# A change to a kernel

A Trainium2 kernel in raw Bass. Each change is traced through the code before it is run; then its result is given, and at the end why.

## The inputs

The reference program's inputs, by name, type and shape:

~~~text
x: float32 [4, 1024, 512]
ctx_1024: float32 [4, 64, 512]
fside_Bx16xSxS2_0: float32 [4, 16, 1024, 64]
L0_xattn_wq: float32 [512, 1024]
L0_xattn_bq: float32 [1024]
L0_xattn_wk: float32 [512, 1024]
L0_xattn_bk: float32 [1024]
L0_xattn_wv: float32 [512, 1024]
L0_xattn_bv: float32 [1024]
L0_xattn_wo: float32 [1024, 512]
L0_xattn_bo: float32 [512]
L0_xattn_ln_g: float32 [512]
L0_xattn_ln_b: float32 [512]
L1_xattn_ln1_g: float32 [512]
L1_xattn_ln1_b: float32 [512]
L1_xattn_ln2_g: float32 [512]
L1_xattn_ln2_b: float32 [512]
L1_xattn_ln3_g: float32 [512]
L1_xattn_ln3_b: float32 [512]
L1_xattn_a1_wq: float32 [512, 512]
L1_xattn_a1_wk: float32 [512, 512]
L1_xattn_a1_wv: float32 [512, 512]
L1_xattn_a1_wo: float32 [512, 512]
L1_xattn_a1_bo: float32 [512]
L1_xattn_a2_wq: float32 [512, 512]
L1_xattn_a2_wk: float32 [512, 512]
L1_xattn_a2_wv: float32 [512, 512]
L1_xattn_a2_wo: float32 [512, 512]
L1_xattn_a2_bo: float32 [512]
L1_xattn_ff_w1: float32 [512, 4096]
L1_xattn_ff_b1: float32 [4096]
L1_xattn_ff_w2: float32 [2048, 512]
L1_xattn_ff_b2: float32 [512]
L1_xattn_d_q1: float32 [1]
L1_xattn_d_k1: float32 [1]
L1_xattn_d_v1: float32 [1]
L1_xattn_d_w1: float32 [1]
L1_xattn_d_q2: float32 [1]
L1_xattn_d_k2: float32 [1]
L1_xattn_d_v2: float32 [1]
L1_xattn_d_w2: float32 [1]
~~~

## The kernel

This version passes the check below. Parts that the changes do not touch are left out, as marked.

~~~python
from contextlib import ExitStack
import concourse.bass as bass
from concourse import mybir
F32 = mybir.dt.float32
F32R = mybir.dt.float32r
BF16 = mybir.dt.bfloat16
FP16 = mybir.dt.float16
ALU = mybir.AluOpType
ACT = mybir.ActivationFunctionType
AX = mybir.AxisListType.X
P = 128
B, S, D = 4, 1024, 512
SC = 64
# ... lines 14 to 16 left out
NC = S // CH
NT = CH // P
# ... lines 19 to 32 left out
F_ORDER = ("g0", "a0", "g1", "d0", "a1", "g2", "d1", "a2", "g3", "d2", "a3", "d3")
F_STEPS = [(g[0], int(g[1]), i) for g in F_ORDER for i in range(4)]
F_AT = {step: k for k, step in enumerate(F_STEPS)}
NF = len(F_STEPS)
PIECES = 2 * len(F_ORDER)
F_RING = 3
PIECE_END = [4 * (v // 2) + (3 if F_ORDER[v // 2][0] == "d" else 2 * (v % 2) + 1) for v in range(PIECES)]
LAG_T = 5
# ... lines 41 to 44 left out
class Plan:
    def __init__(self, ends, late=range(0)):
        self.ends = ends
        self.late = late
def host_quarters(in_A, in_S, m_slots):
# ... lines 50 to 56 left out
    for s in range(M_SLOTS):
        ends.append(first + 4 * in_S + 4 * sum(1 for m in m_slots if m <= s))
    assert ends[-1] == 4 * NF
    return Plan(ends, range(start, start + S_SLOTS))
FROM_S = host_quarters(0, 28, [s for s in range(M_SLOTS) if s not in (16, 21)])
FROM_A = host_quarters(8, 18, (0, 1, 2, 3, 4, 6, 10, 11, 12, 13, 15, 16, 18, 20))
ALONE = Plan([4 * (k + 1) for k in range(NF)])
def begins_in_A(n):
    return n % NC == NC - 1 and n < CHUNKS - 1
def host_plan(n):
    return FROM_A if begins_in_A(n) else FROM_S
def steps_ending(plan, i):
# ... lines 69 to 81 stand in the diff
        for v in range(PIECES):
            if begins_in_A(n):
# ... lines 84 to 90 stand in the diff
def block_order():
    order, slot = [], {}
    for b in range(B):
        first = [(NC * b + c, name) for c in range(NC) for name in ("M0", "N0", "M1", "N1", "q1", "k1", "v1")]
        later = [(NC * b + c, name) for c in range(NC) for name in ("o1", "q2", "o2")]
        for i, key in enumerate(first):
            slot[key] = (1, 0, 2)[i % 3]
        for key in later:
            slot[key] = 1 if key[1] == "q2" else 0
        order += first + later
    nth, count = {}, [0] * 3
    for key in order:
        count[slot[key]] += 1
        nth[key] = count[slot[key]]
    return order, slot, nth
# ... lines 106 to 112 stand in the diff
        return B * int(name[1]) + n // NC
    if name[0] == "N":
        return 8 + B * int(name[1]) + n // NC
    return KEPT[name]
def occupant_before(key):
    same = [k for k in BLOCKS[:BLOCKS.index(key)] if SLOT[k] == SLOT[key]]
    return same[-1] if same else None
def bank_fills():
# ... lines 121 to 127 left out
    for b in range(B):
# ... lines 129 to 137 left out
        for n in range(NC * b, NC * b + NC):
# ... lines 139 to 141 left out
            fills += [("o1", n, t, t % 2) for t in range(NT)]
            fills += [("h2T", n, k, 2 + k) for k in range(KT)]
            fills += [("q2", n, m, m) for m in range(HG)]
            for t in range(NT):
                fills += [("s2", n, t, (4, 2)[t % 2]), ("p2T", n, t, 0), ("a2", n, t, 1)]
            fills += [("o2", n, t, (4, 5, 2, 3)[t]) for t in range(NT)]
# ... lines 148 to 150 left out
    place, count = {}, [0] * 8
    for *key, bank in fills:
        place[tuple(key)] = (bank, count[bank])
        count[bank] += 1
# ... lines 155 to 158 left out
SPLITS = ["k0a", "k0b", "v0a", "v0b", "o0a", "o0b", "k2", "v2", "q1", "k1", "v1"]
RAWS = ["k0a", "k0b", "q0a", "q0b", "v0a", "v0b", "o0a", "o0b", "k2", "v2", "q1", "k1", "v1"]
# ... lines 161 to 165 left out
    def __init__(self, sem, keys, by=1):
        self.sem = sem
        self.value = {key: by * (n + 1) for n, key in enumerate(keys)}
    def at(self, key):
        return self.value[key]
def build(nc, a, out):
    ctx = ExitStack()
    with ctx:
        def sb(name, shape, dt=F32):
            return ctx.enter_context(nc.sbuf_tensor(name, shape, dt))
        def sem(name):
            return ctx.enter_context(nc.semaphore(name))
        def signal(name, keys, by=1):
            return Signal(sem(name), keys, by)
        def scope(items):
            with ExitStack() as s:
                return [s.enter_context(nc.sbuf_tensor(n, sh, dt)) for n, sh, dt in items]
        def dram(name, shape, dt=F32):
            return nc.dram_tensor(name, shape, dt, kind="Internal").ap()
        kept = dram("kept", (22, 2, P, 2048))
        pieces = dram("pieces", (PIECES, 2, P, 1024))
# ... lines 187 to 189 left out
        rows = {n: sb(f"row_{n}", [P, a[n].shape[0]]) for n in
                ("L0_xattn_bo", "L0_xattn_ln_g", "L0_xattn_ln_b", "L1_xattn_a1_bo", "L1_xattn_a2_bo", "L1_xattn_ff_b2")}
        cols = {n: sb(f"col_{n}", [P, a[n].shape[0] // P]) for n in
# ... lines 193 to 220 left out
        (raw0, raw1, ps_hi0, ps_hi1, ps_lo0, ps_lo1, ctx_sb, ctxT_hi, ctxT_lo, k0_hi, k0_lo, v0_hi, v0_lo, bq_hi, bq_lo,
         wq_hi, wq_lo, st_hi0, st_hi1, st_lo0, st_lo1, crow_all, k2q, v2q, pq0, pq1) = scope(
# ... lines 223 to 225 left out
            + [(f"{n}0_{part}", [P, PAIRS, B * SC], F32R) for n in "kv" for part in ("hi", "lo")]
            + [(f"bq_{part}", [P, PAIRS, P], F32R) for part in ("hi", "lo")]
            + [(f"wq_{part}", [P, PAIRS, D], F32R) for part in ("hi", "lo")]
# ... lines 229 to 235 left out
        fourth = scope([("fw_hi3", [P, 1024], F32R), ("fw_lo3", [P, 1024], F32R)])
# ... lines 237 to 241 left out
        h3_hi = sb("h3_hi", [P, KT, CH], F32R)
        h3_lo = sb("h3_lo", [P, KT, CH], F32R)
        w0_hi = sb("w0_hi", [P, 4, 512], F32R)
        w0_lo = sb("w0_lo", [P, 4, 512], F32R)
        (prep_raw, prep_hi, prep_lo) = scope([("prep_raw", [P, 4, 512], F32), ("prep_hi", [P, 4, 512], F32R),
                                              ("prep_lo", [P, 4, 512], F32R)])
        u_hi = sb("u_hi", [P, 4, CH], F32R)
        u_lo = sb("u_lo", [P, 4, CH], F32R)
# ... lines 250 to 255 stand in the diff
        fw_hi.append(fourth[0])
        fw_lo.append(fourth[1])
        (_, w1_hi, w1_lo) = scope([("pad_w1", [P, 28 * 256], F32), ("w1_hi", [P, 4, 512], F32R), ("w1_lo", [P, 4, 512], F32R)])
        (z,) = scope([("z", [P, NT, D], F32)])
        bufs = scope([(f"e0_{i}", [P, 8, SC], F32) for i in range(4)]
                     + [("p0_hi0", [P, CH], F32R), ("p0_hi1", [P, CH], F32R), ("p0_lo0", [P, CH], F32R), ("p0_lo1", [P, CH], F32R)]
                     + [(f"fbias{i}", [P, 8, SC], F32) for i in range(3)] + [("crow", [P, H * SC], F32)])
        e0, p0_hi, p0_lo, fbias, crow = bufs[0:4], bufs[4:6], bufs[6:8], bufs[8:11], bufs[11]
        (_, qt0, qt1) = scope([("pad_qt", [P, NT, D], F32), ("qt0", [P, CH], F32), ("qt1", [P, CH], F32)])
        qt = [qt0, qt1]
        NE, NH = 5, 3
        bufs = scope([(f"e1_{i}", [P, S], F32) for i in range(NE)] + [(f"w1b_{i}", [P, S], FP16) for i in range(NH)]
                     + [(f"w1T_{i}", [P, KEYT, P], BF16) for i in range(8)] + [("q1_turned", [P, HG, CH], BF16)])
        e1, w1b, w1T, q1_turned = bufs[:NE], bufs[NE:NE + NH], bufs[NE + NH:-1], bufs[-1]
        bufs = scope([(f"e2_{i}", [P, H, SC], F32) for i in range(NT)] + [("q2T", [P, HG, CH], BF16)]
# ... lines 271 to 286 left out
        shifted = signal("shifted", [("k0", q) for q in range(4)] + [("v0", q) for q in range(4)])
        ctxT_hi_done = signal("ctxT_hi_done", range(2))
        wq_hi_done = signal("wq_hi_done", range(PAIRS))
        st_hi_done = signal("st_hi_done", [g + (i,) for g in GROUPS for i in range(4)])
        group_stored = [sem(f"group_stored{i}") for i in range(2)]
        small_stored = signal("small_stored", ["crow", "k2s", "v2s"], 16)
        kv2_rounded = signal("kv2_rounded", [("k2", 0), ("k2", 1), ("v2", 0), ("v2", 1)])
        prep_loaded = signal("prep_loaded", PREP, 16)
# ... lines 295 to 300 stand in the diff
        f_loaded = [sem(f"f_loaded{i}") for i in range(F_RING + 1)]
        fbias_loaded = [sem(f"fbias_loaded{i}") for i in range(3)]
        batch_loaded = signal("batch_loaded", range(B), 7 * 16)
        q1_turned_loaded = signal("q1_turned_loaded", range(CHUNKS), 32)
        p0_used = signal("p0_used", [(n, i) for n in chunks for i in range(NT)])
        w1T_used = signal("w1T_used", [(n, g) for n in chunks for g in range(UNITS // 4) if g % 4 < 3])
        xhi_done = signal("xhi_done", [(n, k) for n in chunks for k in range(KT)])
        fbias_ready = signal("fbias_ready", [(n, i) for n in chunks for i in range(STEPS0)])
# ... lines 309 to 314 left out
        norms = [(j, n, t) for ns in batches for part in ((0, 1), (2, 3)) for n in ns
                 for js in ((part,) if part[0] == 0 else ((2,), (3,))) for t in range(NT) for j in js]
        var_ready = signal("var_ready", norms)
        rstd_ready = signal("rstd_ready", norms)
        z_keys = [(j, n, t) for ns in batches for part in ((1,), (2, 3)) for n in ns for j in part for t in range(NT)]
        z_ready = signal("z_ready", z_keys)
        bias_added = signal("bias_added", [key for ns in batches for part in (("bo",), ("a1_bo", "a2_bo", "ff_b2"))
                                           for n in ns for key in [(row, n) for row in part]])
# ... lines 323 to 326 left out
        rounded = signal("rounded", [key for ns in batches for keys in (
            [[(kind, n, m) for kind in ("q1", "k1", "v1") for m in range(4)] for n in ns],
            [[("q2", n, m) for m in range(4)] for n in ns]) for ks in keys for key in ks])
# ... lines 330 to 347 left out
        def wait_filled(eng, key):
            i, n = FILL[key]
            eng.wait_ge(filled[i], n + 1)
        def wait_emptied(eng, key):
            i, n = FILL[key]
            eng.wait_ge(emptied[i], n + 1)
        def wait_block(eng, key):
            eng.wait_ge(w_loaded[SLOT[key]], 32 * NTH[key])
        def wait_block_used(eng, key):
            n, name = key
            if name == "N0":
                eng.wait_ge(p0_used.sem, p0_used.at((n, NT - 1)))
            else:
# ... lines 361 to 372 stand in the diff
            return first_in_S(n) + S_SLOTS
        def xs(n, t):
            return x[:, n % 3 * NT + t, :]
        def by_batch(bank_ap):
            return bank_ap.rearrange("p (m b s) -> p b m s", m=2, b=B)
        def of_head(rows_ap, q, h):
            return rows_ap.rearrange("p b (m h s) -> p b m h s", h=2, s=SC)[:, :, 2 * q:2 * q + 2, h, :]
        block = ctx.enter_context(nc.Block())
        SOURCE = {"k0a": ("L0_xattn_wk", 0, 0), "k0b": ("L0_xattn_wk", 0, 512), "v0a": ("L0_xattn_wv", 0, 0),
                  "v0b": ("L0_xattn_wv", 0, 512), "q0a": ("L0_xattn_wq", 0, 0), "q0b": ("L0_xattn_wq", 0, 512),
                  "o0a": ("L0_xattn_wo", 0, 0), "o0b": ("L0_xattn_wo", 512, 0), "q1": ("L1_xattn_a1_wq", 0, 0),
                  "k1": ("L1_xattn_a1_wk", 0, 0), "v1": ("L1_xattn_a1_wv", 0, 0), "o1": ("L1_xattn_a1_wo", 0, 0),
                  "q2": ("L1_xattn_a2_wq", 0, 0), "k2": ("L1_xattn_a2_wk", 0, 0), "v2": ("L1_xattn_a2_wv", 0, 0),
                  "o2": ("L1_xattn_a2_wo", 0, 0)}
        for j in range(4):
            SOURCE[f"a{j}"] = ("L1_xattn_ff_w1", 0, 512 * j)
            SOURCE[f"g{j}"] = ("L1_xattn_ff_w1", 0, FF + 512 * j)
            SOURCE[f"d{j}"] = ("L1_xattn_ff_w2", 512 * j, 0)
        def source(name):
            w, row, col = SOURCE[name]
            return a[w][row:row + 512, col:col + 512].rearrange("(k p) n -> p k n", p=P)
        def flat(t):
            return t[:].bitcast(F32).rearrange("p k n -> p (k n)")
        @block.sync
        def _(sp):
            def load_raw(name):
                r = RAWS.index(name)
                if r >= 2:
                    last = RAWS[r - 2]
                    if last in SPLITS:
                        sp.wait_ge(split_done.sem, split_done.at(last))
                    else:
                        wait_filled(sp, ("wqT", 3 if last == "q0a" else 7))
                sp.dma_start(raw[r % 2][:], source(name)).then_inc(raw_loaded[r % 2].sem, 16)
            def keep_split(name):
                i = SPLITS.index(name) % 2
                sp.wait_ge(split_done.sem, split_done.at(name))
                sp.dma_start(kept[KEPT[name], 0], flat(ps_hi[i])).then_inc(split_kept.sem, 16)
                sp.dma_start(kept[KEPT[name], 1], flat(ps_lo[i])).then_inc(split_kept.sem, 16)
            def store_rows_M(half, j):
                g = GROUPS.index(("M", half, j))
                wait_emptied(sp, ("M", half, j, 1, 1))
                for part, st in enumerate((st_hi, st_lo)):
                    sp.dma_start(kept[B * half:B * half + B, part, :, 512 * j:512 * j + 512].rearrange("b p n -> p b n"),
                                 st[g % 2][:].bitcast(F32)).then_inc(group_stored[g % 2], 16)
            def store_rows_N(m):
                g = GROUPS.index(("N", m))
                wait_emptied(sp, ("N", m, 1, 1))
                r = 8 + B * (m // 4)
                for part, st in enumerate((st_hi, st_lo)):
                    for h in range(2):
                        for odd in range(2):
                            dst = kept[r:r + B, part, 64 * h:64 * h + 64, 512 * (m % 4):512 * (m % 4) + 512]
                            sp.dma_start(dst.rearrange("(g o) p n -> o p g n", o=2)[odd],
# ... lines 427 to 460 left out
            def load_block(key):
                n, name = key
                last = occupant_before(key)
                if last is not None:
                    wait_block_used(sp, last)
                if name == "q2":
                    wait_filled(sp, ("a1", n, HG - 1))
                if SLOT[key] == 2 and n >= NC:
                    wait_filled(sp, ("f", NC * (n // NC) - 2, NF - 1))
                if name in PREP:
                    wait_prep_kept(sp, name)
                s = SLOT[key]
                sp.dma_start(flat(w_hi[s]), kept[kept_row(key), 0]).then_inc(w_loaded[s], 16)
                sp.dma_start(flat(w_lo[s]), kept[kept_row(key), 1]).then_inc(w_loaded[s], 16)
            def load_piece(n, v):
                r = PIECE_SLOT[n, v]
# ... lines 477 to 488 stand in the diff
                        if PIECE_END[v] == k and after is not None:
                            if not (begins_in_A(after[0]) and after[1] in (0, 8, 9)):
                                load_piece(*after)
            def load_x(n):
                i = n % 3
                if n >= 3:
                    sp.wait_ge(out_stored[i].sem, out_stored[i].at(n - 3))
                b, c = divmod(n, NC)
# ... lines 497 to 511 left out
            def load_batch(b):
# ... lines 513 to 517 left out
                                 ).then_inc(batch_loaded.sem, 16)
                for h in range(2):
                    src = v2s[b * SC:b * SC + SC, :].rearrange("s (m h d) -> h s m d", h=2, d=DH)[h]
                    sp.dma_start(v2[64 * h:64 * h + 64, :, DH * h:DH * h + DH], src).then_inc(batch_loaded.sem, 16)
            def load_prep(name):
                p = PREP.index(name)
                if p > 0:
                    sp.wait_ge(prep_lo_done.sem, prep_lo_done.at(PREP[p - 1]))
                sp.dma_start(prep_raw[:], source(name)).then_inc(prep_loaded.sem, 16)
# ... lines 527 to 540 stand in the diff
                    load_batch(b)
                    load_x(n)
                for i in range(3):
                    load_fbias(n, i)
                if n == 0:
                    load_block((0, "M0"))
                    load_block((0, "N0"))
                    load_block((0, "M1"))
# ... lines 549 to 571 stand in the diff
                if c == 0:
                    load_block((n + 1, "M0"))
                    load_block((n + 1, "N0"))
                    load_block((n + 1, "M1"))
                elif n > NC:
# ... lines 577 to 584 stand in the diff
                    turn_queries(n - 1)
            def turn_queries(n):
                for h in range(2):
                    sp.dma_start(q1_turned[64 * h:64 * h + 64, :, :], q1[n % NC][64 - 64 * h:128 - 64 * h, :, :]
                                 ).then_inc(q1_turned_loaded.sem, 16)
# ... lines 590 to 599 stand in the diff
            def middle(n):
                last_of_batch = n % NC == NC - 1
                if n == 0:
                    for v in range(F_RING):
                        load_piece(0, v)
                for s in range(M_SLOTS):
                    if n >= 1:
# ... lines 607 to 612 stand in the diff
                        wait_block_used(sp, (n, "q2"))
                        turn_queries(n + 1)
                    if s == 10 and last_of_batch and n + 1 < CHUNKS:
                        load_block((n + 1, "M0"))
                    if s == 18 and n + 1 < CHUNKS:
                        if last_of_batch:
                            load_block((n + 1, "N0"))
                if n >= 1:
                    store_out(n - 1)
# ... lines 622 to 641 left out
        def _(pool):
# ... lines 643 to 647 left out
            for i, name in enumerate(SPLITS):
                pool.wait_ge(split_hi_done.sem, split_hi_done.at(name))
                r = RAWS.index(name) % 2
                pool.tensor_tensor(ps_lo[i % 2][:], raw[r][:], ps_hi[i % 2][:].bitcast(F32), ALU.subtract
                                   ).then_inc(split_done.sem, 1)
            def prep_low(name):
                pool.wait_ge(prep_hi_done.sem, prep_hi_done.at(name))
                pool.tensor_tensor(prep_lo[:], prep_raw[:], prep_hi[:].bitcast(F32), ALU.subtract
                                   ).then_inc(prep_lo_done.sem, 1)
# ... lines 657 to 659 left out
            def add_bias(n, bias):
                xc = x[:, n % 3 * NT:n % 3 * NT + NT, :]
                row = rows[bias][:].rearrange("p (o d) -> p o d", o=1).broadcast_to((P, NT, D))
                pool.tensor_tensor(xc, xc, row, ALU.add).then_inc(bias_added.sem, 1)
            def cross(n):
# ... lines 665 to 671 left out
                for i in range(STEPS0 + 2):
                    if i < STEPS0:
                        number = n * STEPS0 + i
                        half = i // NT
                        pool.wait_ge(fbias_loaded[number % 3], 16 * (number // 3 + 1))
                        f = fbias[number % 3][:].rearrange("p h s -> p (h s)")
                        pool.tensor_tensor(f, f, crow[:, 512 * half:512 * half + 512], ALU.add).then_inc(fbias_ready.sem, 1)
                    m = i - 2
                    if m >= 0:
                        pool.wait_ge(sum0_ready.sem, sum0_ready.at((n, m)))
                        pool.sem_inc(waits_over, 1)
# ... lines 683 to 690 stand in the diff
                    rsqrt(0, n, t)
                    rsqrt(1, n, t)
                    host(A_TAIL + t)
# ... lines 694 to 701 stand in the diff
                    wait_filled(pool, ("p1T", n, u - NH))
# ... lines 703 to 709 stand in the diff
                        pool.wait_ge(u_hi_done.sem, u_hi_done.at((n, j, m)))
                        pool.tensor_tensor(u_lo[:, m, :], gate[:, m, :], u_hi[:, m, :].bitcast(F32), ALU.subtract
                                           ).then_inc(u_lo_done.sem, 1)
            def self_attention(n):
                for s in range(S_SLOTS):
                    u = s - 2
# ... lines 716 to 723 stand in the diff
                        feed(n - 1, host_plan(n - 1), first_in_S(n) + s)
            def middle(n):
                def host(s):
                    if n >= 1:
# ... lines 728 to 733 stand in the diff
                        pool.wait_ge(z_ready.sem, z_ready.at((2, n, NT - 1)))
                        add_bias(n, "L1_xattn_a2_bo")
                for s in range(2 * NT):
                    host(2 * NT + 2 + s)
                    t = s - 1
                    if 0 <= t < NT:
                        pool.wait_ge(sum2_ready.sem, sum2_ready.at((n, t)))
                        pool.sem_inc(waits_over, 1)
# ... lines 742 to 766 left out
        def _(act):
# ... lines 768 to 779 left out
            def split_high(name):
                i, r = SPLITS.index(name), RAWS.index(name)
                act.wait_ge(raw_loaded[r % 2].sem, raw_loaded[r % 2].at(name))
                if i >= 2:
                    last = SPLITS[i - 2]
                    if last in SPLIT_END:
                        wait_filled(act, SPLIT_END[last])
                    else:
                        act.wait_ge(split_kept.sem, split_kept.at(last))
                act.activation(ps_hi[i % 2][:], raw[r % 2][:], ACT.Copy).then_inc(split_hi_done.sem, 1)
            def shift_pairs(kind, q, hi, bias, factor):
                key = (kind, q)
                wait_filled(act, key)
                for m in (2 * q, 2 * q + 1):
                    part = bank(bank_of(key))[:, 256 * (m % 2):256 * (m % 2) + 256]
                    act.activation(hi[:, m, :], part, ACT.Identity, bias=bias[:, m:m + 1], scale=factor)
                    ins = act.activation(part, part, ACT.Identity, bias=bias[:, m:m + 1], scale=factor)
                ins.then_inc(shifted.sem, 1)
            def high_rows_M(half, j):
                g = GROUPS.index(("M", half, j))
                if g >= 2:
                    wait_group_stored(act, g - 2)
                for i in range(4):
                    key = ("M", half, j, i // 2, i % 2)
                    wait_filled(act, key)
                    act.activation(of_head(st_hi[g % 2][:], i // 2, i % 2), by_batch(bank(bank_of(key))), ACT.Copy
                                   ).then_inc(st_hi_done.sem, 1)
            def high_rows_N(m):
                g = GROUPS.index(("N", m))
                wait_group_stored(act, g - 2)
                for pair in range(2):
                    for h in range(2):
                        key = ("N", m, pair, h)
                        wait_filled(act, key)
                        act.activation(st_hi[g % 2][:, 2 * h + pair, :], bank(bank_of(key)), ACT.Copy).then_inc(st_hi_done.sem, 1)
# ... lines 815 to 822 left out
            for i in range(2):
                wait_filled(act, ("ctxT", i))
                act.activation(ctxT_hi[:, 2 * i:2 * i + 2, :], bank(bank_of(("ctxT", i))).rearrange("p (k t) -> p k t", k=2),
                               ACT.Copy).then_inc(ctxT_hi_done.sem, 1)
# ... lines 827 to 829 left out
            for m in range(PAIRS):
                wait_filled(act, ("wqT", m))
                act.activation(wq_hi[:, m, :], bank(bank_of(("wqT", m))), ACT.Copy).then_inc(wq_hi_done.sem, 1)
            split_high("v0a")
            split_high("v0b")
            for i in range(8):
                key = ("crow", i // 2, i % 2)
                wait_filled(act, key)
                act.activation(of_head(crow_all[:], i // 2, i % 2), by_batch(bank(bank_of(key))), ACT.Copy, scale=0.5
# ... lines 839 to 860 left out
            def prep_high(name):
                p = PREP.index(name)
                act.wait_ge(prep_loaded.sem, prep_loaded.at(name))
                if p > 0:
                    wait_prep_kept(act, PREP[p - 1])
                act.activation(prep_hi[:], prep_raw[:], ACT.Copy).then_inc(prep_hi_done.sem, 1)
            def affine(key, hi, view=lambda v: v, **kw):
                i = bank_of(key)
                wait_filled(act, key)
                act.activation(hi, view(bank(i)), ACT.Identity, **kw)
                act.activation(bank(i), bank(i), ACT.Identity, **kw).then_inc(hi_done.sem, 1)
            def norm_T(kind, n, g, bias, hi):
                for k in range(KT):
                    affine((kind, n, k), hi[:, k, :], scale=cols[g][:, k:k + 1], bias=cols[bias][:, k:k + 1])
            def quantise(key, inv_delta):
# ... lines 876 to 882 stand in the diff
                        if m == 0 and (j > 0 or n > 0):
                            wait_filled(act, ("f", n if j else n - 1, F_AT["d", j - 1 if j else 3, 3]))
                        wait_emptied(act, ("f", n, k))
                        act.activation(u_hi[:, m, :], gate[:, m, :], ACT.Copy).then_inc(u_hi_done.sem, 1)
                for k in steps_due(plan, 1, i):
                    kind, j, m = F_STEPS[k]
                    if kind == "g":
                        key = ("f", n, k)
# ... lines 891 to 900 left out
            def cross(n):
# ... lines 902 to 905 left out
                for k in range(KT):
                    wait_filled(act, ("xT", n, k))
                    act.activation(ht_hi[:, k, :], bank(bank_of(("xT", n, k))), ACT.Copy).then_inc(xhi_done.sem, 1)
                for i in range(STEPS0 + 2):
                    if i < STEPS0:
                        act.wait_ge(s0_ready.sem, s0_ready.at((n, i)))
                        act.activation(e0[i % 4][:], e0[i % 4][:], ACT.Exp).then_inc(e0_done.sem, 1)
                    m = i - 2
                    if m >= 0:
                        wait_filled(act, ("p0T", n, m))
                        if 0 <= m - 2 < NT:
                            act.wait_ge(p0_used.sem, p0_used.at((n, m - 2)))
# ... lines 918 to 928 stand in the diff
                host(A_TAIL + NT)
                host(A_TAIL + NT + 1)
# ... lines 931 to 939 stand in the diff
                        act.wait_ge(maxed1.sem, maxed1.at((n, s)))
                        act.activation(nb1[:, s % 4:s % 4 + 1], mx1[:, s % 4:s % 4 + 1], ACT.Copy,
                                       scale=nscale[:, 0:1]).then_inc(nb_ready.sem, 1)
                        act.wait_ge(nb_ready.sem, nb_ready.at((n, s)))
                        if s >= NE:
                            act.wait_ge(w1_ready.sem, w1_ready.at((n, s - NE)))
                        i = bank_of(("s1", n, s))
                        act.activation(e1[s % NE][:], psum[:, i:i + 2, :].rearrange("p i n -> p (i n)"), ACT.Exp,
                                       bias=nb1[:, s % 4:s % 4 + 1], scale=scale[:, 0:1],
                                       accum_out=sum1[:, s % 8:s % 8 + 1]).then_inc(emptied[i], 1)
# ... lines 950 to 957 stand in the diff
            def weighted_high(n, hg):
                affine(("a1", n, hg), ht_hi[:, hg, :], scale=unit_v[:, 0:1])
            def middle(n):
                def host(s):
                    if n >= 1:
# ... lines 963 to 968 stand in the diff
                        norm_T("h2T", n, "L1_xattn_ln2_g", "L1_xattn_ln2_b", ht_hi)
                    quantise(("q2", n, m), inv[:, 4:5])
                for s in range(NT + 3):
                    host(2 * NT + 2 + s)
                    if s < NT:
                        wait_emptied(act, ("s2", n, s))
                        act.activation(e2[s][:], e2[s][:], ACT.Exp, scale=scale[:, 1:2]).then_inc(e2_done.sem, 1)
                    t = s - 3
# ... lines 977 to 993 left out
        def _(dve):
# ... lines 995 to 1021 left out
            def lo_part(lo, v, hi):
                return dve.tensor_tensor(lo, v, hi.bitcast(F32), ALU.subtract)
# ... lines 1024 to 1032 left out
            def low_rows_M(half, j):
                g = GROUPS.index(("M", half, j)) % 2
# ... lines 1035 to 1039 left out
            def low_rows_N(m):
                g = GROUPS.index(("N", m)) % 2
# ... lines 1042 to 1046 left out
            def take_rounded(key, buf, dst):
                wait_emptied(dve, key)
                link(dve.tensor_scalar(dst, buf, -ROUND, Q_HIGH, ALU.add, ALU.min))
                landed()
                return dve.tensor_scalar(dst, dst, Q_LOW, None, ALU.max)
# ... lines 1052 to 1069 left out
            for i in range(2):
                dst = k2q[:, 2 * i:2 * i + 2, :].rearrange("p m t -> p (m t)")
                take_rounded(("k2", i), pq[i][:], dst).then_inc(kv2_rounded.sem, 1)
# ... lines 1073 to 1076 left out
            def quantise(key, dst):
                r = rounds[0]
                rounds[0] += 1
                take_rounded(key, qt[r % 2][:], dst).then_inc(rounded.sem, 1)
            def quantise_turned(key, dst):
# ... lines 1082 to 1087 left out
                link(dve.tensor_scalar(dst[0:64], buf[64:128, :], Q_LOW, None, ALU.max))
                landed()
                dve.tensor_scalar(dst[64:128], buf[0:64, :], Q_LOW, None, ALU.max).then_inc(rounded.sem, 1)
# ... lines 1091 to 1103 left out
            def normalise(j, n, t):
                dve.wait_ge(rstd_ready.sem, rstd_ready.at((j, n, t)))
                dve.tensor_scalar(z[:, t, :], xs(n, t), mv[:, t, 0:1], rstd[:, t:t + 1],
                                  ALU.subtract, ALU.mult).then_inc(z_ready.sem, 1)
# ... lines 1108 to 1112 left out
            def feed(n, plan, i):
                for k in steps_due(plan, 1, i):
# ... lines 1115 to 1126 left out
            def cross(n):
# ... lines 1128 to 1135 left out
                for i in range(STEPS0 + 2):
                    if i < STEPS0:
# ... lines 1138 to 1149 left out
                        dve.tensor_tensor(e, e, top, ALU.subtract).then_inc(s0_ready.sem, 1)
# ... lines 1151 to 1165 left out
                for t in range(NT):
# ... lines 1167 to 1172 left out
                    link(dve.scalar_tensor_tensor(xt, xt, mv[:, t, 0:1], rows["L0_xattn_ln_g"][:], ALU.subtract, ALU.mult))
# ... lines 1174 to 1181 left out
                if n % NC == NC - 1 and n > NC:
                    wait_filled(dve, ("f", NC * (n // NC) - 1, PIECE_END[6]))
# ... lines 1184 to 1228 left out
            def middle(n):
# ... lines 1230 to 1233 left out
                for s in range(NT + 2):
                    host(s)
                    if s < NT:
                        residual_variance("o1", 2, n, s, EPS1)
                    if 1 <= s <= NT:
                        normalise(2, n, s - 1)
                for m in range(HG):
# ... lines 1241 to 1243 left out
                    quantise(("q2", n, m), q2T[:, m, :])
                for s in range(2 * NT):
                    host(2 * NT + 2 + s)
                    if s < NT:
# ... lines 1248 to 1254 left out
                        emptied_bank(dve.tensor_tensor(e2[s][:], sc, top, ALU.subtract), key)
# ... lines 1256 to 1276 left out
                    if 0 <= t < NT:
                        if t == 0:
                            dve.wait_ge(bias_added.sem, bias_added.at(("a2_bo", n)))
                        residual_variance("o2", 3, n, t, EPS1)
# ... lines 1281 to 1296 left out
        def _(pe):
# ... lines 1298 to 1303 left out
            def wait_bank(i, key):
                n = sum(1 for k in FILL if FILL[k][0] == i and ORDER[k] < ORDER[key])
# ... lines 1306 to 1308 left out
            def three(o, s_hi, s_lo, m_hi, m_lo, first, last):
                pe.matmul(o, s_hi, m_hi, start=first, stop=False)
                pe.matmul(o, s_hi, m_lo, start=False, stop=False)
                return pe.matmul(o, s_lo, m_hi, start=False, stop=last)
            def nothing(k):
                pass
            def context_features(key, name, m, columns):
                i = SPLITS.index(name) % 2
# ... lines 1317 to 1341 left out
            for m in range(PAIRS):
                name = ("q0a", "q0b")[m // 4]
                r = RAWS.index(name) % 2
# ... lines 1345 to 1354 left out
            def three_of_heads(fills, parts):
                for i, (first, last) in enumerate(((True, False), (False, False), (False, True))):
                    for h in range(2):
                        s_hi, s_lo, m_hi, m_lo = parts(slice(64 * h, 64 * h + 64))
                        ins = pe.matmul(fills[h], (s_hi, s_hi, s_lo)[i], (m_hi, m_lo, m_hi)[i], start=first, stop=last)
                        if last:
                            yield ins
            def keys_of_pairs(keys, m, parts):
                for key in keys:
                    wait_empty(key)
                for i in range(2):
                    o = [bank(bank_of(key))[:, 256 * i:256 * i + 256] for key in keys]
                    ins = list(three_of_heads(o, lambda p: (*parts(p, m + i), k0_hi[p, m + i, :], k0_lo[p, m + i, :])))
# ... lines 1368 to 1386 left out
            for m in range(PAIRS):
                name = ("o0a", "o0b")[m // 4]
                i = SPLITS.index(name) % 2
# ... lines 1390 to 1392 left out
                for pair in range(2):
# ... lines 1394 to 1397 left out
                    ins = list(three_of_heads([bank(bank_of(key)) for key in keys], lambda p: (
# ... lines 1399 to 1405 left out
            i = SPLITS.index("v2") % 2
# ... lines 1407 to 1422 left out
            def token_major(o, block_key, t, hi, lo, first=True, last=True, wait=nothing):
                s = SLOT[block_key]
                q = slice(t * P, t * P + P)
                for k in range(KT):
                    wait(k)
                    ins = three(o, hi(k, q), lo(k, q), w_hi[s][:, k, :], w_lo[s][:, k, :], first and k == 0, last and k == KT - 1)
# ... lines 1429 to 1444 left out
            def feed(n, plan, i):
                for quarter in range(plan.ends[i - 1] if i else 0, plan.ends[i]):
# ... lines 1447 to 1453 left out
                    if kind == "d":
# ... lines 1455 to 1459 left out
                        r = PIECE_SLOT[n, v]
                        w = [t[r][:].rearrange("p (k n) -> p k n", n=512)[:, k % 2, :] for t in (fw_hi, fw_lo)]
                        ts = slice(m * P, m * P + P)
                        ins = three(o, u_hi[:, k, ts], u_lo[:, k, ts], w[0], w[1], k == 0, k == KT - 1)
                    else:
# ... lines 1465 to 1469 left out
                        r = PIECE_SLOT[n, v]
                        cs = slice(m % 2 * P, m % 2 * P + P)
                        w = [t[r][:].rearrange("p (k n) -> p k n", n=256)[:, k, cs] for t in (fw_hi, fw_lo)]
# ... lines 1473 to 1536 left out
            def self_attention(n):
                last = n // NC * NC + NC - 1
                pe.wait_ge(rounded.sem, rounded.at(("v1", last, 3)))
# ... lines 1540 to 1542 left out
                for s in range(S_SLOTS):
# ... lines 1544 to 1562 left out
                    g, part = divmod(s - LAG_T - 4, 4)
                    if 0 <= g < UNITS // 4 and part < 2:
                        hg, t = divmod(g, 4)
                        key = ("a1", n, hg)
                        if part == 0:
# ... lines 1568 to 1570 left out
                        for k in range(4 * part, 4 * part + 4):
# ... lines 1572 to 1575 left out
                        if part == 1:
# ... lines 1577 to 1582 left out
            def middle(n):
# ... lines 1584 to 1588 left out
                for t in range(NT + 2):
                    host(t)
                    if t < NT:
                        key = ("o1", n, t)
                        if t == 0:
                            wait_block(pe, (n, "o1"))
                            wait_emptied(pe, ("a1", n, HG - 1))
                        wait_empty(key)
                        done(token_major(bank(bank_of(key)), (n, "o1"), t, of_ht_hi, of_ht_lo), key)
                    if t >= 2:
                        norm_T("h2T", 2, n, t - 2)
                for m in range(HG):
                    host(NT + 2 + m)
                    key = ("q2", n, m)
                    if m == 0:
                        wait_block(pe, (n, "q2"))
                    wait_empty(key)
                    done(feature_major(key, (n, "q2"), m, when_split("h2T", n, m == 0)), key)
                for s in range(2 * NT):
                    host(2 * NT + 2 + s)
                    if s < NT:
                        key = ("s2", n, s)
                        if s == 0:
                            pe.wait_ge(batch_loaded.sem, batch_loaded.at(n // NC))
                            pe.wait_ge(rounded.sem, rounded.at(("q2", n, HG - 1)))
# ... lines 1614 to 1639 left out
                    if t >= 0:
                        key = ("o2", n, t)
                        if t == 0:
                            wait_block(pe, (n, "o2"))
# ... lines 1644 to 1647 left out
                        done(token_major(bank(bank_of(key)), (n, "o2"), t, of_ht_hi, of_ht_lo), key)
# ... lines 1649 to 1667 left out
def kernel(**inputs):
# ... lines 1669 to 1673 left out
    for name in NAMES:
        v = np.ascontiguousarray(inputs[name])
        arrays[f"in_{name}"] = v
        aps[SHORT.get(name, name)] = nc.dram_tensor(f"in_{name}", v.shape, mybir.dt.from_np(v.dtype), kind="ExternalInput").ap()
# ... lines 1678 to 1680 left out
~~~

## The check

Each version is built for the chip and then run in the instruction-level simulator with its race detector on. The run must end, and the outputs must be finite and agree with the reference within bounds. A version can fail by a data race, a semaphore race, a deadlock, NaN or inf, wrong values, a read of memory that it has not written, or a refusal by the build. The simulator fills memory that was never written with NaN and refuses most reads of bytes that still belong to an earlier tile.

## Change 1, to the kernel above

~~~diff
--- before.py
+++ after.py
@@ -69,13 +69,15 @@
     if not 0 <= i < len(plan.ends):
         return range(0)
     return range(plan.ends[i - 1] // 4 if i else 0, plan.ends[i] // 4)
-LAG_HIGH, LAG_LOW = 2, 3
+LAG_HIGH, LAG_LOW, LAG_KEEP = 2, 3, 4
 def steps_due(plan, lag, i):
     def ended(i):
-        last = max(j - (lag if j in plan.late else 1) for j in range(i - 3, i + 1))
+        last = max(j - (lag if j in plan.late else 1) for j in range(i - lag, i + 1))
         last = min(last, len(plan.ends) - 1)
         return plan.ends[last] // 4 if last >= 0 else 0
     return range(ended(i - 1), ended(i))
+def pieces_due(plan, lag, i):
+    return [v + F_RING for k in steps_due(plan, lag, i) for v in range(PIECES - F_RING) if PIECE_END[v] == k]
 def piece_order():
     slot, nth, last, count, latest = {}, {}, {}, [0] * 4, [None] * 4
     for n in range(CHUNKS):
@@ -84,7 +86,7 @@
                 i = (3, 2)[v % 2] if v < 8 else (v - 8) % 3
             else:
                 i = (v + 1) % 3
-            count[i] += 1
+            count[i] += n > 0
             slot[n, v], nth[n, v], last[n, v] = i, count[i], latest[i]
             latest[i] = (n, v)
     return slot, nth, last, {key: after for after, key in last.items() if key is not None}
@@ -106,7 +108,8 @@
 BLOCKS, SLOT, NTH = block_order()
 PIECE_SLOT, PIECE_NTH, PIECE_LAST, PIECE_NEXT = piece_order()
 KEPT = {"q1": 16, "k1": 17, "v1": 18, "o1": 19, "q2": 20, "o2": 21}
-PREP = ["o1", "q2", "o2"] + list(F_ORDER)
+PREP = ["o1", "q2", "o2"]
+PREP_IN = {0: ["o1", "q2"], 1: ["o2"]}
 def kept_row(key):
     n, name = key
     if name[0] == "M":
@@ -250,6 +253,7 @@
         gate = sb("gate", [P, 4, CH])
         w2_hi, w2_lo = scope([("w2_hi", [P, 4, 512], F32R), ("w2_lo", [P, 4, 512], F32R)])
         fw_hi, fw_lo = [], []
+        unsplit = scope([(f"unsplit{i}", [P, 1024], F32) for i in range(2 * F_RING)])[1::2]
         for i in range(F_RING):
             fw_hi.append(sb(f"fw_hi{i}", [P, 1024], F32R))
             fw_lo.append(sb(f"fw_lo{i}", [P, 1024], F32R))
@@ -295,6 +299,11 @@
         prep_hi_done = signal("prep_hi_done", PREP)
         prep_lo_done = signal("prep_lo_done", PREP)
         prep_kept = sem("prep_kept")
+        raw_piece_loaded = [signal(f"raw_piece_loaded{i}", [v for v in range(PIECES) if PIECE_SLOT[0, v] == i], 16)
+                            for i in range(F_RING)]
+        piece_hi_done = signal("piece_hi_done", range(PIECES))
+        piece_lo_done = signal("piece_lo_done", range(PIECES))
+        piece_kept = [signal(f"piece_kept{i}", [v for v in range(PIECES) if PIECE_SLOT[0, v] == i], 32) for i in range(F_RING)]
         x_loaded = [signal(f"x_loaded{i}", [n for n in chunks if n % 3 == i], 16) for i in range(3)]
         out_stored = [signal(f"out_stored{i}", [n for n in chunks if n % 3 == i], 16) for i in range(3)]
         w_loaded = [sem(f"w_loaded{i}") for i in range(3)]
@@ -361,12 +370,18 @@
                 last = {"M0": ("s0", n, NT - 1), "M1": ("s0", n, STEPS0 - 1), "N1": ("o0", n, NT - 1)}
                 wait_filled(eng, last.get(name, (name, n, 3)))
         def wait_prep_kept(eng, name):
-            eng.wait_ge(prep_kept, 16 * sum(2 if p in KEPT else 4 for p in PREP[:PREP.index(name) + 1]))
+            eng.wait_ge(prep_kept, 32 * (PREP.index(name) + 1))
         def wait_group_stored(eng, g):
             dmas = sum(GROUP_DMAS[GROUPS[i][0]] for i in range(g % 2, g + 1, 2))
             eng.wait_ge(group_stored[g % 2], 16 * dmas)
         def wait_piece(eng, n, v):
-            eng.wait_ge(f_loaded[PIECE_SLOT[n, v]], 32 * PIECE_NTH[n, v])
+            if n == 0:
+                eng.wait_ge(piece_lo_done.sem, piece_lo_done.at(v))
+            else:
+                eng.wait_ge(f_loaded[PIECE_SLOT[n, v]], 32 * PIECE_NTH[n, v])
+        def wait_piece_kept(eng, v):
+            kept_in = piece_kept[PIECE_SLOT[0, v]]
+            eng.wait_ge(kept_in.sem, kept_in.at(v))
         def first_in_S(n):
             return NC * A_SLOTS if begins_in_A(n - 1) else 0
         def first_in_M(n):
@@ -477,12 +492,34 @@
                 if PIECE_LAST[n, v] is not None:
                     before, piece = PIECE_LAST[n, v]
                     wait_filled(sp, ("f", before, PIECE_END[piece]))
+                if n == 0:
+                    if v >= F_RING:
+                        wait_piece_kept(sp, v - F_RING)
+                    w, row, col = SOURCE[F_ORDER[v // 2]]
+                    if F_ORDER[v // 2][0] == "d":
+                        src = a[w][row + 256 * (v % 2):row + 256 * (v % 2) + 256, :]
+                    else:
+                        src = a[w][:, col + 256 * (v % 2):col + 256 * (v % 2) + 256]
+                    n_cols = src.shape[1]
+                    sp.dma_start(unsplit[r][:].rearrange("p (k n) -> p k n", n=n_cols),
+                                 src.rearrange("(k p) n -> p k n", p=P)).then_inc(raw_piece_loaded[r].sem, 16)
+                    return
                 if r == F_RING:
                     wait_filled(sp, ("a1", n, HG - 1))
-                wait_prep_kept(sp, F_ORDER[v // 2])
+                if n == 1:
+                    for last in range(PIECES - F_RING, PIECES):
+                        wait_piece_kept(sp, last)
                 sp.dma_start(fw_hi[r][:].bitcast(F32), pieces[v, 0]).then_inc(f_loaded[r], 16)
                 sp.dma_start(fw_lo[r][:].bitcast(F32), pieces[v, 1]).then_inc(f_loaded[r], 16)
+            def keep_piece(v):
+                r = PIECE_SLOT[0, v]
+                sp.wait_ge(piece_lo_done.sem, piece_lo_done.at(v))
+                sp.dma_start(pieces[v, 0], fw_hi[r][:].bitcast(F32)).then_inc(piece_kept[r].sem, 16)
+                sp.dma_start(pieces[v, 1], fw_lo[r][:].bitcast(F32)).then_inc(piece_kept[r].sem, 16)
             def feed(n, plan, i):
+                if n == 0:
+                    for v in pieces_due(plan, LAG_KEEP, i):
+                        keep_piece(v)
                 for k in steps_ending(plan, i):
                     for v in range(PIECES):
                         after = PIECE_NEXT.get((n, v))
@@ -527,14 +564,7 @@
             def keep_prep(name):
                 sp.wait_ge(prep_lo_done.sem, prep_lo_done.at(name))
                 for part, t in enumerate((prep_hi, prep_lo)):
-                    if name in KEPT:
-                        sp.dma_start(kept[KEPT[name], part], flat(t)).then_inc(prep_kept, 16)
-                    else:
-                        v = 2 * F_ORDER.index(name)
-                        for i in range(2):
-                            src = t[:, 2 * i:2 * i + 2, :] if name[0] == "d" else t[:, :, 256 * i:256 * i + 256]
-                            dst = pieces[v + i, part].rearrange("p (k n) -> p k n", n=512 if name[0] == "d" else 256)
-                            sp.dma_start(dst, src.bitcast(F32)).then_inc(prep_kept, 16)
+                    sp.dma_start(kept[KEPT[name], part], flat(t)).then_inc(prep_kept, 16)
             def cross(n):
                 b, c = divmod(n, NC)
                 if c == 0:
@@ -549,23 +579,18 @@
                 if c == 0:
                     load_x(n + 1)
                 if n < NC:
-                    load_prep(PREP[4 * n])
+                    load_prep(PREP_IN[n][0])
                 for i in range(3, 7):
                     load_fbias(n, i)
                 load_block((n, "N1"))
-                if n < NC:
-                    keep_prep(PREP[4 * n])
-                    load_prep(PREP[4 * n + 1])
                 load_fbias(n, 7)
                 load_block((n, "q1"))
                 load_block((n, "k1"))
-                if n < NC:
-                    keep_prep(PREP[4 * n + 1])
-                    load_prep(PREP[4 * n + 2])
                 load_block((n, "v1"))
                 if n < NC:
-                    keep_prep(PREP[4 * n + 2])
-                    load_prep(PREP[4 * n + 3])
+                    keep_prep(PREP_IN[n][0])
+                    if n == 0:
+                        load_prep(PREP_IN[n][1])
                 else:
                     for s in range(A_SLOTS):
                         feed(NC * b - 1, FROM_A, A_SLOTS * c + s)
@@ -577,8 +602,8 @@
                     wait_filled(sp, ("q1", n, 3))
                     for v in (8, 9):
                         load_piece(NC * b - 1, v)
-                if n < NC:
-                    keep_prep(PREP[4 * n + 3])
+                if n == 0:
+                    keep_prep(PREP_IN[n][1])
                 if c == NC - 1:
                     wait_block_used(sp, (n, "k1"))
                     sp.wait_ge(rounded.sem, rounded.at(("q1", n, 3)))
@@ -590,10 +615,6 @@
             def self_attention(n):
                 load_block((n, "o1"))
                 for s in range(S_SLOTS):
-                    if n == 0 and s % 8 == 0 and s // 8 < len(PREP) - 8:
-                        load_prep(PREP[8 + s // 8])
-                    if n == 0 and s % 8 == 7 and s // 8 < len(PREP) - 8:
-                        keep_prep(PREP[8 + s // 8])
                     if n >= 1:
                         feed(n - 1, host_plan(n - 1), first_in_S(n) + s)
                 load_block((n, "q2"))
@@ -607,6 +628,9 @@
                         feed(n - 1, host_plan(n - 1), first_in_M(n) + s)
                     if s == 2 and begins_in_A(n):
                         load_piece(n, 0)
+                    if n == 0 and s == 8:
+                        for v in range(F_RING):
+                            keep_piece(v)
                     if s == 4:
                         load_block((n, "o2"))
                     if s == 12 and not last_of_batch:
@@ -683,8 +707,6 @@
                         e = e0[m % 4][:]
                         r = rr[m % 2][:, 0:8].rearrange("p (g o) -> p g o", o=1).broadcast_to((P, 8, SC))
                         pool.tensor_tensor(e, e, r, ALU.mult).then_inc(p0_ready.sem, 1)
-                    if n < NC and i == 2:
-                        prep_low(PREP[4 * n])
                     host(1 + i)
                 host(A_TAIL - 1)
                 for t in range(NT):
@@ -694,8 +716,8 @@
                 host(A_TAIL + NT)
                 host(A_TAIL + NT + 1)
                 if n < NC:
-                    for i in range(1, 4):
-                        prep_low(PREP[4 * n + i])
+                    for name in PREP_IN[n]:
+                        prep_low(name)
             def scale_unit(n, u):
                 pool.wait_ge(rec_ready.sem, rec_ready.at((n, u // 2)))
                 if u >= NH:
@@ -703,7 +725,15 @@
                 pool.sem_inc(waits_over, 1)
                 pool.tensor_scalar(w1b[u % NH][:], e1[u % NE][:], rec1[:, u % 8:u % 8 + 1], HALF,
                                    ALU.mult, ALU.add).then_inc(w1_ready.sem, 1)
+            def piece_low(v):
+                r = PIECE_SLOT[0, v]
+                pool.wait_ge(piece_hi_done.sem, piece_hi_done.at(v))
+                pool.tensor_tensor(fw_lo[r][:], unsplit[r][:], fw_hi[r][:].bitcast(F32), ALU.subtract
+                                   ).then_inc(piece_lo_done.sem, 1)
             def feed(n, plan, i):
+                if n == 0:
+                    for v in pieces_due(plan, LAG_LOW, i):
+                        piece_low(v)
                 for k in steps_due(plan, LAG_LOW, i):
                     kind, j, m = F_STEPS[k]
                     if kind == "a":
@@ -716,8 +746,6 @@
                     if u == 8:
                         pool.wait_ge(z_ready.sem, z_ready.at((1, n, NT - 1)))
                         add_bias(n, "L1_xattn_a1_bo")
-                    if n == 0 and u % 8 == 4 and u // 8 < len(PREP) - 8:
-                        prep_low(PREP[8 + u // 8])
                     if 0 <= u < UNITS:
                         scale_unit(n, u)
                     if n >= 1:
@@ -728,6 +756,9 @@
                         feed(n - 1, host_plan(n - 1), first_in_M(n) + s)
                 for s in range(2 * NT + 2):
                     host(s)
+                    if n == 0 and s == NT + 2:
+                        for v in range(F_RING):
+                            piece_low(v)
                     if s < NT:
                         rsqrt(2, n, s)
                     if s == NT:
@@ -876,7 +907,14 @@
                 r = rounds[0]
                 rounds[0] += 1
                 round_up(key, qt[r % 2][:], inv_delta, (rounded.sem, r - 1) if r >= 2 else None)
+            def piece_high(v):
+                r = PIECE_SLOT[0, v]
+                act.wait_ge(raw_piece_loaded[r].sem, raw_piece_loaded[r].at(v))
+                act.activation(fw_hi[r][:], unsplit[r][:], ACT.Copy).then_inc(piece_hi_done.sem, 1)
             def feed(n, plan, i):
+                if n == 0:
+                    for v in pieces_due(plan, LAG_HIGH, i):
+                        piece_high(v)
                 for k in steps_due(plan, LAG_HIGH, i):
                     kind, j, m = F_STEPS[k]
                     if kind == "a":
@@ -918,11 +956,9 @@
                         elif m - 2 >= NT:
                             wait_filled(act, ("o0", n, m - 2 - NT))
                         act.activation(p0_hi[m % 2][:], bank(1), ACT.Copy).then_inc(phi_done.sem, 1)
-                    if n < NC and i == 1:
-                        prep_high(PREP[4 * n])
                     host(1 + i)
                 if n < NC:
-                    prep_high(PREP[4 * n + 1])
+                    prep_high(PREP_IN[n][0])
                 for s in range(A_TAIL - 1, A_TAIL + NT):
                     host(s)
                 norm_T("h1T", n, "L1_xattn_ln1_g", "L1_xattn_ln1_b", ht_hi)
@@ -931,9 +967,8 @@
                 for i, kind in enumerate(("q1", "k1", "v1")):
                     for m in range(4):
                         quantise((kind, n, m), inv[:, i:i + 1])
-                if n < NC:
-                    prep_high(PREP[4 * n + 2])
-                    prep_high(PREP[4 * n + 3])
+                if n == 0:
+                    prep_high(PREP_IN[n][1])
             def self_attention(n):
                 for s in range(S_SLOTS):
                     if s < UNITS:
@@ -950,8 +985,6 @@
                     hg, at = divmod(s - LAG_T - 18, 16)
                     if hg >= 0 and at == 0:
                         weighted_high(n, hg)
-                    if n == 0 and s % 8 == 3 and s // 8 < len(PREP) - 8:
-                        prep_high(PREP[8 + s // 8])
                     if n >= 1:
                         feed(n - 1, host_plan(n - 1), first_in_S(n) + s)
                 weighted_high(n, HG - 1)
@@ -963,6 +996,9 @@
                         feed(n - 1, host_plan(n - 1), first_in_M(n) + s)
                 for s in range(NT + 2):
                     host(s)
+                    if n == 0 and s == NT + 1:
+                        for v in range(F_RING):
+                            piece_high(v)
                 for m in range(HG):
                     host(NT + 2 + m)
                     if m == 0:
~~~

### Trace

1. The diff, hunk by hunk.
 - `LAG_KEEP = 4`; `steps_due` scans `i - lag`; new `pieces_due`.
 - `count[i] += n > 0`, so `PIECE_NTH` skips chunk 0.
 - `PREP` shrinks to o1, q2, o2; `PREP_IN` added.
 - New scope `unsplit`, laid out before `fw_hi`/`fw_lo`.
 - New semaphores `raw_piece_loaded`, `piece_hi_done`, `piece_lo_done`, `piece_kept`.
 - `wait_prep_kept` becomes 32 per name; `wait_piece` splits on n; `wait_piece_kept` is new.
 - `load_piece` gets a raw path for n == 0 and a wait for n == 1; `keep_piece` is new and the sync `feed` is extended.
 - `keep_prep`, `cross`, `self_attention` on sync: prep moved or removed.
 - `middle` on sync: `keep_piece` at s == 8.
 - Pool: `prep_low` moved, `piece_low` added. Act: `prep_high` moved, `piece_high` added.

2. Sizes. The old prep calls used `PREP[4 * n]` to `PREP[4 * n + 3]` for n < NC, then `PREP[8 + ...]`, so NC = 2; `PREP_IN` has keys 0 and 1, which agrees. B = 4 gives 8 chunks; CH = 512 and NT = 4. `begins_in_A(1)` is then 1 % 2 == 1 and 1 < 7, true; `begins_in_A(0)` is false. `F_ORDER` has 12 groups, so NF = 48 and PIECES = 24.

3. `steps_due`. The term j = i gives at least i - lag, and any dropped j below i - lag gives at most i - lag - 2, so lags 1 and 2 lose nothing. Lag 4 needs j = i - 4 at most, which is scanned. Ranges stay monotone over the step from normal slots into late ones. Closed.

4. `unsplit` memory. `scope` releases its tensors, so six 4 KiB tensors sit where `fw_hi0, fw_lo0, fw_hi1, ...` land next. Indices 1, 3, 5 are `fw_lo0..2`. Does the raw data survive until it is subtracted? `piece_high` reads it into `fw_hi[r]`, then `piece_low` subtracts in place elementwise on Pool after `piece_hi_done`. The bytes match exactly, and no space is added. The ring also lies over `w2_hi/w2_lo`; sync has passed `wait_block_used(sp, (n, "k1"))` for n = 1, after q1 on the PE, before `middle(0)` loads pieces. Closed.

5. Prep. Sync in `cross(0)` issues o1, keeps it after v1's load, loads q2, then keeps q2; `cross(1)` does o2. Act makes o1 high after the step loop and q2 after the v1 quantising; Pool runs `prep_low` at its end of `cross`. All block loads Pool needs precede the first keep, so no cycle appears. `prep_kept` runs 32, 64, 96; q2's high part waits for 32 and o2's for 64, so no later keep can fill an earlier wait. `gate` and `u_*` alias the prep buffers, but sync's load of (0, "o2") waits for 96, and chunk 0's feed-forward comes after that block's use. Closed.

6. Chunk 0's pieces: PIECE_SLOT is (v + 1) % 3. Pieces 0, 1, 2 load at the start of `middle(0)` without waits, go high on Act at s = 5, low on Pool at s = 6, and are kept by sync at s = 8. Later: load v waits for `f` of v - 3 and for `piece_kept` of v - 3. Is the keep already on sync's own queue? The ends of v - 3 and v are at least 4 steps apart (v = 21: 39 and 43). In M one step per slot at most ends, with lag 1, so keep precedes; `feed` also issues keeps before loads. In S the printed plan gives 28 steps, but S_SLOTS is left out; four steps in four slots or fewer would need a far shorter S than UNITS allows. Nothing printed shows a block here. Fill order 0..23 matches the signal keys.

7. f_loaded counts. Chunk 0 increments none, `PIECE_NTH` counts none, and chunk 1 onward counts 32 per load. Consistent.

8. The new wait for n == 1:
 `if n == 1: for last in range(PIECES - F_RING, PIECES): wait_piece_kept(sp, last)`.
 It is reached by every `load_piece(1, v)`. When is the first? Sync's `middle` has `if s == 2 and begins_in_A(n): load_piece(n, 0)`. For n = 1 that is a load of (1, 0) at s = 2 of `middle(1)`; its slot is (3, 2)[0] = 3, with no previous piece.

9. Which pieces are kept by then? Chunk 0 runs on FROM_S: 28 steps in S, and M slot s completes step 28 + s for s < 16. `feed(0, ...)` at M slot 2 runs just before the load, and with lag 1 has passed steps 0..29. Piece 14 ends at 4·7 + 1 = 29, so the newest keep is 17. Piece 21 is due when piece 18 ends at step 39, that is M slot 12; piece 23 follows piece 20's end at step 41, M slot 14.

10. Semaphore values. Piece 21 has slot 1; its keys 0, 3, ..., 21 are eight, so the wait is `piece_kept[1]` >= 256. At s = 2 the slot-1 keeps issued are 0 to 15, six of them, 192. Only `keep_piece` increments it, and `keep_piece` is issued by sync alone, later in the same instruction stream. Sync stops at this wait, so the remaining keeps are never issued. Could another engine help? Act and Pool make high and low parts, but neither touches `piece_kept`. The Trainium skill's architecture page says each engine has its own instruction stream and they meet only through semaphores, so nothing passes sync's blocked wait.

11. Consequences. Sync also owes the loads of chunk 0's later pieces; `piece_lo_done` for them never comes and the PE stops in `feed`, then Act, DVE and Pool. No exemption covers (1, 0): the `after[1] in (0, 8, 9)` test only skips the ring-driven load and leaves the one at s = 2.

12. Weighing. Aliasing, prep counts and ring order closed. The wait at `middle(1)`, s = 2, is certain on every schedule: sync waits for 256 on a semaphore that only its own later instructions raise from 192. The forecast is a hang.

Verdict before the run: it deadlocks (chance of passing: 3 in 100).

### Result

The version deadlocked.

~~~text
DeadlockException: Deadlock detected!
simulate(): machine quiescent with 24 timeline(s) still parked — deadlock:
  core 0 I-11383: parked on SemWait { wait: SyncWait { sync_type: semaphore, id: 178, ant_name: Some("hi_done"), wait_mode: sem_ge_imm, wait_value: Some(29), wait_reg: None }, receive_overhead_ns: 7 }
  core 0 I-2218: parked on SemWait { wait: SyncWait { sync_type: semaphore, id: 142, ant_name: Some("piece_hi_done"), wait_mode: sem_ge_imm, wait_value: Some(19), wait_reg: None }, receive_overhead_ns: 35 }
[cut]
~~~

## Trying a fix

Steps 8 to 11 found this fault. `piece_hi_done` >= 19 is piece 18: sync parks at (1, 0) in slot 2 of `middle(1)`, before issuing piece 18's raw load at slot 3. Whose `hi_done` wait stops at 29 rests on left-out lines; the list is cut. The repair tried here exempts spare-slot loads yet retains protection for the ring.

~~~diff
--- before.py
+++ after.py
@@ -507,5 +507,5 @@
                 if r == F_RING:
                     wait_filled(sp, ("a1", n, HG - 1))
-                if n == 1:
+                elif n == 1:
                     for last in range(PIECES - F_RING, PIECES):
                         wait_piece_kept(sp, last)
~~~

Piece (1, 0) uses slot 3, and its stored copy was already awaited by load (0, 3). The first ring load, (1, 1), follows step 47 at M slot 20; keeps 21 to 23 are issued by slot 14. Waiting for all three there also puts the later rewriting of the `w2` tensors laid over the ring behind these keeps. The main risk is a race or a wrong count hidden behind the hang, in left-out code. Chance of passing: 88 in 100.

The patched version passed the check.

The pass confirms that the hang is gone; the patched version was not run on a chip. The patch cures it: loads into the spare slot skip the wait, while (1, 1) still waits for all three final keeps. It waits for 21 and 23 sooner than needed. `load_block`, before `w2_hi` and `w2_lo` are rewritten, is another place for those two waits.

## Why change 1 failed

A wait placed before the instructions that raise its count, in the same stream, can never end when no other stream raises it. The rule comes from the code, with the Trainium skill's own instruction stream per engine: a chip would hang too (not run). Before the change, `load_piece` called `wait_prep_kept` for its own group, whose stores sync had issued in `cross` and `self_attention`, before `middle(1)`.

The trace in hindsight. The forecast was right. Steps 8 to 10 decided it, and their counts hold. Step 11 has the order of the stops wrong where it writes that the PE stops, "then Act, DVE and Pool": Act stops first, in `piece_high(18)` at M slot 4, and Pool with it, while the PE needs piece 18 only at step 36, slot 8, after q2 fills that need Act's h2T. Step 6 leaned on the left-out `S_SLOTS` when it wrote "a far shorter S than UNITS allows"; the pass of the patched version agrees with it for this input. That pass also fits the closings on in-place splitting, prep counts and `f_loaded`.

To carry over. When a load in one instruction stream gains a wait for stores which that same stream issues, find the earliest place where the load is called, including an early prefetch, and count which stores have been issued by then.
